# Rotary grouped-query causal attention followed by a top-1 routed expert feed-forward

A Trainium2 kernel in raw Bass, and a series of changes to it. Each change is traced through the code, then its result is given.

The kernel normalizes eight blocks of 512 tokens, applies rotary embedding, and forms queries, keys and values with TensorE. Queries and keys are split into three bf16 parts that go through DRAM (`qd`, `kd`) into `Qop` and `Kop`, where 72 rows carry all nine part products and rows 96 and 97 carry the negated row maximum. The main loop runs rounds of eleven slots and staggers the maximum, score, exponential, value-product and output stages of 32 (block, group) steps. Routed expert work from `todo`, gathered and scattered by indirect DMA, fills the same slots. `Flow` keeps one queue per engine, and the semaphore marks that `do` and `dma` return order the queues against each other.

## The inputs

The reference program's inputs, by name, type and shape:

~~~text
L0_attn_X: float32 [8, 512, 128]
L0_attn_W_q: float32 [128, 128]
L0_attn_W_k: float32 [32, 128]
L0_attn_W_v: float32 [32, 128]
L0_attn_W_o: float32 [128, 128]
L0_ffn_centroids: float32 [8, 128]
L0_ffn_gamma: float32 [8, 128]
L0_ffn_beta: float32 [8, 128]
L0_ffn_W1: float32 [8, 512, 128]
L0_ffn_b1: float32 [8, 512]
L0_ffn_W2: float32 [8, 128, 512]
L0_ffn_b2: float32 [8, 128]
~~~

## The kernel

This version passes the check below.

~~~python
from contextlib import ExitStack
import numpy as np
import concourse.bass as bass
from concourse import mybir
F32 = mybir.dt.float32
BF16 = mybir.dt.bfloat16
I32 = mybir.dt.int32
ALU = mybir.AluOpType
ACT = mybir.ActivationFunctionType
AX = mybir.AxisListType.X
P = 128
NB = 8
NI = 4
NK = NB * NI
S = 512
D = 128
NH = 16
NG = 4
E = 8
F = 512
EPS = 1e-5
SCALE = 1.0 / float(np.sqrt(np.float32(8)))
NT = (NK * P + E * (P - 1)) // P
ROW = 1168
C_W1, C_W2, C_G, C_B, C_B1, C_B2 = 0, 512, 1024, 1025, 1026, 1040
K_ID, K_TRI, K_ONE, K_COS, K_SIN, K_MASK = 0, 128, 256, 512, 768, 1177
K_IE, K_IE8, K_J, K_T, K_P, K_Z, K_TOK = 1024, 1032, 1040, 1072, 1112, 1113, 1145
KW = 1177 + 512
XW = D + 2
NY = NK * P + NT * P
SPLIT = [(a, c) for a in range(3) for c in range(3)]
MROW = 96
class Flow:
    ENGINES = ("sync", "gpsimd", "scalar", "tensor", "vector")
    def __init__(self, nc, ctx):
        self.nc, self.ctx = nc, ctx
        self.queue = {e: [] for e in self.ENGINES}
        self.count, self.sems = {}, {}
        self.waited = {e: {} for e in self.ENGINES}
    def mark(self, sem, step):
        if sem not in self.sems:
            self.sems[sem] = self.ctx.enter_context(self.nc.semaphore(sem))
            self.count[sem] = 0
        self.count[sem] += step
        return sem, self.count[sem]
    def wait(self, eng, after):
        for m in after:
            if m is not None and self.waited[eng].get(m[0], 0) < m[1]:
                self.waited[eng][m[0]] = m[1]
                self.queue[eng].append(lambda e, s=self.sems[m[0]], v=m[1]: e.wait_ge(s, v))
    def do(self, eng, fn, after=(), sem=None, step=1):
        self.wait(eng, after)
        if sem is None:
            self.queue[eng].append(fn)
            return None
        m = self.mark(sem, step)
        self.queue[eng].append(lambda e, s=self.sems[sem]: fn(e).then_inc(s, step))
        return m
    def dma(self, eng, fn, after=(), sem=None):
        return self.do(eng, fn, after, sem, 16)
    def run(self, block):
        for name in self.ENGINES:
            def body(e, q=self.queue[name]):
                for f in q:
                    f(e)
            (block.sync if name == "sync" else block.gpsimd if name == "gpsimd" else block.scalar if name == "scalar"
             else block.tensor if name == "tensor" else block.vector)(body)
def build(nc, X_d, wq_d, wkv_d, wo_d, cen_d, tab_d, cst_d, pad_d, blank_d, out_d):
    with ExitStack() as ctx:
        fl = Flow(nc, ctx)
        do, dma = fl.do, fl.dma
        def sb(name, shape, dt=F32):
            return ctx.enter_context(nc.sbuf_tensor(name, shape, dt))
        def ps(name, shape, dt=F32):
            return ctx.enter_context(nc.psum_tensor(name, shape, dt))
        def dram(name, shape, dt=F32):
            return nc.dram_tensor(name, shape, dt, kind="Internal").ap()
        xs_d = dram("xs_d", (NT * P, XW))
        ys_d = dram("ys_d", (NY, D))
        od = [dram(f"od{b}", (NG, P, S)) for b in range(NB)]
        rd = [dram(f"rd{b}", (P, 64)) for b in range(NB)]
        qd = [dram(f"qd{b}", (P, 3, S), BF16) for b in range(NB)]
        kd = [dram(f"kd{b}", (32, 3, S), BF16) for b in range(NB)]
        cst = sb("cst", [P, KW])
        idf = cst[:, K_ID:K_ID + P]
        idb = sb("idb", [P, P], BF16)
        trib = sb("trib", [P, P], BF16)
        oneb = sb("oneb", [P, P], BF16)
        cosT = cst[:, K_COS:K_COS + 256].rearrange("p (i c) -> p i c", i=NI)
        sinT = cst[:, K_SIN:K_SIN + 256].rearrange("p (i c) -> p i c", i=NI)
        wq = sb("wq", [P, P])
        wkv = sb("wkv", [P, 64])
        wo = sb("wo", [P, P])
        cen = sb("cen", [P, E])
        X = sb("X", [P, NK, D])
        xh = sb("xh", [P, NK, XW])
        xr = sb("xr", [P, NK, D])
        rt = sb("rt", [P, NI, 64])
        xnT = sb("xnT", [P, S])
        xrT = sb("xrT", [P, S])
        qp = sb("qp", [P, 3, S], BF16)
        kp = sb("kp", [P, 3, P], BF16)
        qr = sb("qr", [P, S])
        kr = sb("kr", [P, P])
        Qop = sb("Qop", [P, 2, NH, S], BF16)
        Kop = sb("Kop", [P, 2, NG, S], BF16)
        V = sb("V", [P, NK, NG, 32])
        PT = [sb(f"PT{i}", [P, 4 * 1280]) for i in range(2)]
        st1, st2 = sb("st1", [P, NK, 6]), sb("st2", [P, NK, 6])
        mv1, mv2 = sb("mv1", [P, NK, 2]), sb("mv2", [P, NK, 2])
        rs1, rs2, nb2 = (sb(n, [P, NK]) for n in ("rs1", "rs2", "nb2"))
        mx = sb("mx", [P, 2, 4, NI])
        nm = sb("nm", [P, 2, 2, 4, NI], BF16)
        mT = sb("mT", [32, 2, P], BF16)
        O = sb("O", [P, 2, S])
        den = sb("den", [P, S])
        rc = sb("rc", [P, 64])
        attT = sb("attT", [P, 2, S])
        xrf = xr[:, :, :].rearrange("p k d -> p (k d)")
        wt = [sb(f"wt{i}", [P, ROW])[:, :] for i in range(2)] + [xrf[:, 0:ROW]]
        xt = [sb(f"xt{i}", [P, XW])[:, :] for i in range(2)] + [xrf[:, ROW:ROW + XW]]
        tid = sb("tid", [P, 3], I32)
        hT = sb("hT", [P, 2, P])
        h1 = sb("h1", [P, 2, 4, P])
        yt = sb("yt", [P, 2, D])
        sc = sb("sc", [P, NK, E])
        smx, sam, alpha, ea = (sb(n, [P, NK]) for n in ("smx", "sam", "alpha", "ea"))
        eq, oh, tot, incl = (sb(n, [P, NK, E]) for n in ("eq", "oh", "tot", "incl"))
        ohb = sb("ohb", [P, NK, E], BF16)
        cmpn = sb("cmpn", [P, E, 32])
        ntl, tend, tst = (sb(n, [P, E]) for n in ("ntl", "tend", "tst"))
        cmpt = sb("cmpt", [P, NT, E])
        et = sb("et", [P, NT])
        posf = sb("posf", [P, NK])
        posi = sb("posi", [P, NK], I32)
        widx = sb("widx", [P, NT], I32)
        MX = [ps(f"MX{i}", [P, 512]) for i in range(2)]
        SC = [ps(f"SC{i}", [P, 512]) for i in range(2)]
        PV = ps("PV", [P, 512])
        MI = [ps(f"MI{i}", [P, 512]) for i in range(3)]
        banks = {"next": 0, "free": [[], [], []], "held": [False] * 3}
        pending = []
        clock = [0]
        def later(slots, fn):
            if clock[0] == 0:
                fn()
            else:
                pending.append((clock[0] + slots, len(pending), fn))
        def tick():
            clock[0] += 1
            while any(p[0] <= clock[0] for p in pending):
                first_pending()
        def first_pending():
            p = min(pending, key=lambda x: x[0])
            pending.remove(p)
            p[2]()
        def misc():
            k = banks["next"] % 3
            banks["next"] += 1
            while banks["held"][k]:
                first_pending()
            banks["held"][k] = True
            return k
        def release(k, mark):
            banks["held"][k] = False
            banks["free"][k] = [mark]
        mi_free = banks["free"]
        def load_x(b):
            return dma("sync", lambda e: e.dma_start(
                X[:, NI * b:NI * b + NI, :], X_d[b].rearrange("(i p) d -> p i d", p=P)), sem=f"l_x{b}")
        def load_pad(u):
            dma("sync", lambda e: e.dma_start(
                Kop[72:P, u, :, :].bitcast(F32).rearrange("p g s -> p (g s)"), pad_d[:, 0:1024]), sem=f"pad{u}")
            return dma("sync", lambda e: e.dma_start(
                Qop[72:P, u, :, :].bitcast(F32).rearrange("p h s -> p (h s)"), pad_d[:, 1024:5120]), sem=f"pad{u}")
        x_in = [load_x(0)]
        l_c = dma("sync", lambda e: e.dma_start(cst[:, :], cst_d), sem="l_cst")
        for t, s in ((wkv, wkv_d), (wq, wq_d), (cen, cen_d), (wo, wo_d)):
            l_w = dma("sync", lambda e, t=t, s=s: e.dma_start(t[:, :], s), sem="l_w")
        x_in += [load_x(1), load_x(2)]
        pads = [load_pad(0)]
        x_in += [load_x(b) for b in range(3, NB)]
        consts = None
        for t, k in ((idb, K_ID), (trib, K_TRI), (oneb, K_ONE)):
            consts = do("scalar", lambda e, t=t, k=k: e.activation(t[:, :], cst[:, k:k + P], ACT.Copy),
                        [l_c], "consts")
        z_v = do("gpsimd", lambda e: e.memset(V[:, :, :, :], 1.0), sem="clr")
        do("gpsimd", lambda e: e.memset(xh[:, :, D + 1], 0.0), sem="clr")
        z_tok = do("gpsimd", lambda e: e.tensor_copy(xh[:, :, D], cst[:, K_TOK:K_TOK + NK]), [l_c], sem="clr")
        st = {}
        def stats(which, b0, b1):
            dst, mv = (st1, mv1) if which == 1 else (st2, mv2)
            ks = range(NI * b0, NI * b1)
            for k in ks:
                src = X[:, k, :] if which == 1 else xh[:, k, 0:D]
                a = do("vector", lambda e, k=k, src=src: e.bn_stats(dst[:, k, :], src),
                       [x_in[k // NI] if which == 1 else st["n", k // NI]], "v_ln")
            for k in ks:
                a2 = do("vector", lambda e, k=k: e.bn_aggr(mv[:, k, :], dst[:, k, :]), [a], "v_ln")
            if which == 1:
                invert(1, b0, b1, a2)
            st["mv", which] = a2
        def invert(which, b0, b1, after):
            mv, rs = (mv1, rs1) if which == 1 else (mv2, rs2)
            r = rs[:, NI * b0:NI * b1]
            a = do("vector", lambda e: e.tensor_scalar(r, mv[:, NI * b0:NI * b1, 1], EPS, None, ALU.add), [after],
                   "v_ln")
            a = do("scalar", lambda e: e.activation(r, r, ACT.Sqrt), [a], "a_ln")
            a = do("vector", lambda e: e.reciprocal(r, r), [a], "v_ln")
            if which == 2:
                a = do("vector", lambda e: e.scalar_tensor_tensor(
                    out=nb2[:, NI * b0:NI * b1], in0=mv[:, NI * b0:NI * b1, 0], scalar=-1.0, in1=r, op0=ALU.mult,
                    op1=ALU.mult), [a], "v_ln")
            for b in range(b0, b1):
                st["rs", which, b] = a
        def stats2(b):
            stats(2, b, b + 1)
        def rstd2():
            invert(2, 0, NB, st["mv", 2])
        def norm(b):
            for k in range(NI * b, NI * b + NI):
                st["n", b] = do("vector", lambda e, k=k: e.tensor_scalar(
                    xh[:, k, 0:D], X[:, k, :], mv1[:, k, 0:1], rs1[:, k:k + 1], ALU.subtract, ALU.mult),
                    [st["rs", 1, b]], "v_ln")
        def residual(b):
            k0 = NI * b
            st["xs", b] = do("gpsimd", lambda e: e.tensor_tensor(
                X[:, k0:k0 + NI, :], X[:, k0:k0 + NI, :], xh[:, k0:k0 + NI, 0:D], ALU.add), [st["n", b]], "g_xs")
        def renorm(b):
            for k in range(NI * b, NI * b + NI):
                st["h", b] = do("scalar", lambda e, k=k: e.activation(
                    xh[:, k, 0:D], xh[:, k, 0:D], ACT.Identity, bias=nb2[:, k:k + 1], scale=rs2[:, k:k + 1]),
                    [st["rs", 2, b], st["r", b], st["xs", b], st["xnTp", b]], "a_xh")
        def router_in(b):
            k0, m = NI * b, misc()
            for i in range(NI):
                t = do("tensor", lambda e, i=i: e.transpose(MI[m][:, i * P:i * P + P], xh[:, k0 + i, 0:D], idf),
                       [l_c, st["n", b]] + mi_free[m], "p_xnT")
            st["xnTp", b] = t
            def read():
                st["xnTc"] = do("scalar", lambda e: e.activation(xnT[:, :], MI[m][:, :], ACT.Copy),
                                [t, st.get("xnT")], "a_xnT")
                release(m, st["xnTc"])
            later(1, read)
        def router(b):
            k0, m = NI * b, misc()
            for i in range(NI):
                t = do("tensor", lambda e, i=i: e.matmul(MI[m][:, i * E:i * E + E], xnT[:, i * P:i * P + P],
                                                         cen[:, :], start=True, stop=True),
                       [st["xnTc"], l_w] + mi_free[m], "p_sc")
            st["xnT"] = t
            def read():
                st["sc"] = do("vector", lambda e: e.tensor_copy(
                    sc[:, k0:k0 + NI, :], MI[m][:, 0:NI * E].rearrange("p (i c) -> p i c", i=NI)), [t], "v_sc")
                release(m, st["sc"])
            later(1, read)
        def rope(b, eng):
            v = xh[:, NI * b:NI * b + NI, 0:D].rearrange("p i (c two) -> p i c two", two=2)
            xe, xo = v[:, :, :, 0], v[:, :, :, 1]
            lo, hi = xr[:, NI * b:NI * b + NI, 0:64], xr[:, NI * b:NI * b + NI, 64:128]
            sem = "v_rope" if eng == "vector" else "g_rope"
            w = [st["n", b], l_c, st.get("rt")]
            do(eng, lambda e: e.tensor_tensor(lo, xe, cosT, ALU.mult), w, sem)
            a = do(eng, lambda e: e.tensor_tensor(rt[:, :, :], xo, sinT, ALU.mult), w, sem)
            a = do(eng, lambda e: e.tensor_tensor(lo, lo, rt[:, :, :], ALU.subtract), [a], sem)
            do(eng, lambda e: e.tensor_tensor(hi, xe, sinT, ALU.mult), sem=sem)
            a = do(eng, lambda e: e.tensor_tensor(rt[:, :, :], xo, cosT, ALU.mult), [a], sem)
            a = do(eng, lambda e: e.tensor_tensor(hi, hi, rt[:, :, :], ALU.add), [a], sem)
            st["r", b] = st["rt"] = a
        def project_in(b):
            m = misc()
            for i in range(NI):
                t = do("tensor", lambda e, i=i: e.transpose(MI[m][:, i * P:i * P + P], xr[:, NI * b + i, :], idf),
                       [l_c, st["r", b]] + mi_free[m], "p_xrT")
            st["xrTp", b] = t
            def read():
                st["xrTc"] = do("scalar", lambda e: e.activation(xrT[:, :], MI[m][:, :], ACT.Copy),
                                [t, st.get("xrT")], "a_xrT")
                release(m, st["xrTc"])
            later(1, read)
        def project_v(b):
            k0, m = NI * b, misc()
            for i in range(NI):
                t = do("tensor", lambda e, i=i: e.matmul(MI[m][:, i * 32:i * 32 + 32], xrT[:, i * P:i * P + P],
                                                         wkv[:, 32:64], start=True, stop=True),
                       [st["xrTc"], l_w] + mi_free[m], "p_q")
            st["xrT"] = t
            def read():
                st["V", b] = do("vector", lambda e: e.tensor_copy(
                    V[:, k0:k0 + NI, :, 0:8], MI[m][:, 0:P].rearrange("p (i g d) -> p i g d", i=NI, g=NG)),
                    [t, z_v], "v_v")
                release(m, st["V", b])
            later(1, read)
        def project(b, key):
            m = misc()
            part, rem, n = (qp, qr, S) if key == "q" else (kp, kr, P)
            src = MI[m][:, 0:n]
            if key == "q":
                t = do("tensor", lambda e: e.matmul(src, wq[:, :], xrT[:, :], start=True, stop=True),
                       [st["xrTc"], l_w] + mi_free[m], "p_q")
            else:
                for c in range(NI):
                    t = do("tensor", lambda e, c=c: e.matmul(
                        MI[m][32 * c:32 * c + 32, 0:P], wkv[:, 0:32], xrT[:, c * P:c * P + P], start=True, stop=True),
                        [st["xrTc"], l_w] + mi_free[m], "p_q")
            st["xrT"] = t
            def part0():
                a = do("scalar", lambda e: e.activation(part[:, 0, :], src, ACT.Copy), [t, st.get(key)], "a_sp")
                later(1, lambda: rest1(a))
            def rest1(a):
                v = do("vector", lambda e: e.tensor_tensor(rem[:, :], src, part[:, 0, :], ALU.subtract),
                       [a, st.get((key, "r"))], "v_sp")
                release(m, v)
                later(1, lambda: part1(v))
            def part1(v):
                a = do("scalar", lambda e: e.activation(part[:, 1, :], rem[:, :], ACT.Copy), [v], "a_sp")
                later(1, lambda: part2(a))
            def part2(a):
                v = do("vector", lambda e: e.tensor_tensor(part[:, 2, :], rem[:, :], part[:, 1, :], ALU.subtract),
                       [a], "v_sp")
                st[key, "r"] = v
                if key == "q":
                    st[key] = dma("sync", lambda e: e.dma_start(qd[b], qp[:, :, :]), [v], "st_q")
                else:
                    for c in range(NI):
                        st[key] = dma("sync", lambda e, c=c: e.dma_start(
                            kd[b][:, :, c * P:c * P + P], kp[32 * c:32 * c + 32, :, :]), [v], "st_k")
            later(1, part0)
        def operands(b):
            u = b % 2
            free = [pads[u]] + [st.get(("scored", b - 2, g)) for g in range(NG)]
            for r, (a, c) in enumerate(SPLIT):
                dma("sync", lambda e, r=r, a=a: e.dma_start(
                    Qop[8 * r:8 * r + 8, u, :, :], qd[b][:, a, :].rearrange("(h d) t -> d h t", d=8)),
                    [st["q"]] + free, f"ld_op{u}")
                st["op", b] = dma("sync", lambda e, r=r, c=c: e.dma_start(
                    Kop[8 * r:8 * r + 8, u, :, :], kd[b][:, c, :].rearrange("(g d) t -> d g t", d=8)),
                    [st["k"]] + free, f"ld_op{u}")
        def route():
            seq = lambda fn, after=(), eng="vector": do(eng, fn, list(after), "v_rt")
            bc = lambda a: a.unsqueeze(2).to_broadcast([P, NK, E])
            kc = lambda o, n: cst[:, o:o + n]
            a = seq(lambda e: e.tensor_reduce(smx[:, :], sc[:, :, :], AX, ALU.max), [st["sc"], l_c])
            x = do("scalar", lambda e: e.activation(ea[:, :], smx[:, :], ACT.Exp, scale=-1.0), [a], "a_al")
            a = seq(lambda e: e.tensor_tensor(eq[:, :, :], sc[:, :, :], bc(smx[:, :]), ALU.is_equal), [a])
            a = seq(lambda e: e.scalar_tensor_tensor(
                out=eq[:, :, :], in0=eq[:, :, :], scalar=-8.0,
                in1=kc(K_IE8, E).unsqueeze(1).to_broadcast([P, NK, E]), op0=ALU.mult, op1=ALU.add), [a])
            a = seq(lambda e: e.tensor_reduce(sam[:, :], eq[:, :, :], AX, ALU.min), [a])
            a = seq(lambda e: e.tensor_tensor(oh[:, :, :], kc(K_IE, E).unsqueeze(1).to_broadcast([P, NK, E]),
                                              bc(sam[:, :]), ALU.is_equal), [a])
            a = seq(lambda e: e.tensor_copy(ohb[:, :, :], oh[:, :, :]), [a])
            m = misc()
            flat = ohb[:, :, :].rearrange("p k c -> p (k c)")
            do("tensor", lambda e: e.matmul(MI[m][:, 0:256], trib[:, :], flat, start=True, stop=True),
               [a, consts] + mi_free[m], "p_rt")
            t = do("tensor", lambda e: e.matmul(MI[m][:, 256:512], oneb[:, :], flat, start=True, stop=True),
                   sem="p_rt")
            a = seq(lambda e: e.tensor_scalar(ea[:, :], ea[:, :], 1.0, None, ALU.add), [x])
            st["alpha"] = seq(lambda e: e.reciprocal(alpha[:, :], ea[:, :]), [a])
            a = seq(lambda e: e.tensor_copy(tot[:, :, :], MI[m][:, 256:512].rearrange("p (k c) -> p k c", c=E)), [t])
            for c in range(E):
                a2 = seq(lambda e, c=c: e.tensor_tensor_scan(incl[:, :, c], tot[:, :, c], kc(K_Z, NK), 0.0, ALU.add,
                                                             ALU.add), [a])
            a = seq(lambda e: e.tensor_tensor(
                cmpn[:, :, :], incl[:, NK - 1, :].unsqueeze(2).to_broadcast([P, E, 32]),
                kc(K_J, 32).unsqueeze(1).to_broadcast([P, E, 32]), ALU.is_gt), [a2])
            a = seq(lambda e: e.tensor_reduce(ntl[:, :], cmpn[:, :, :], AX, ALU.add), [a])
            a = seq(lambda e: e.tensor_tensor_scan(tend[:, :], ntl[:, :], kc(K_Z, E), 0.0, ALU.add, ALU.add), [a])
            a3 = seq(lambda e: e.tensor_tensor(tst[:, :], tend[:, :], ntl[:, :], ALU.subtract), [a])
            a = seq(lambda e: e.tensor_tensor(incl[:, :, :], incl[:, :, :], tot[:, :, :], ALU.subtract), [a2])
            a = seq(lambda e: e.scalar_tensor_tensor(
                out=incl[:, :, :], in0=tst[:, :].unsqueeze(1).to_broadcast([P, NK, E]), scalar=float(P),
                in1=incl[:, :, :], op0=ALU.mult, op1=ALU.add), [a, a3])
            a = seq(lambda e: e.tensor_tensor(incl[:, :, :], MI[m][:, 0:256].rearrange("p (k c) -> p k c", c=E),
                                              incl[:, :, :], ALU.add), [a])
            release(m, a)
            a = seq(lambda e: e.tensor_tensor(incl[:, :, :], incl[:, :, :], oh[:, :, :], ALU.mult), [a])
            a = seq(lambda e: e.tensor_reduce(posf[:, :], incl[:, :, :], AX, ALU.add), [a])
            st["pos"] = seq(lambda e: e.tensor_copy(posi[:, :], posf[:, :]), [a])
            a = seq(lambda e: e.tensor_tensor(
                cmpt[:, :, :], kc(K_T, NT).unsqueeze(2).to_broadcast([P, NT, E]),
                tend[:, :].unsqueeze(1).to_broadcast([P, NT, E]), ALU.is_ge), [a3])
            a = seq(lambda e: e.tensor_reduce(et[:, :], cmpt[:, :, :], AX, ALU.add), [a])
            a = seq(lambda e: e.tensor_scalar(et[:, :], et[:, :], float(E - 1), float(P), ALU.min, ALU.mult), [a])
            a = seq(lambda e: e.tensor_scalar(et[:, :], et[:, :], kc(K_P, 1), None, ALU.add), [a])
            st["widx"] = seq(lambda e: e.tensor_copy(widx[:, :], et[:, :]), [a])
        def weights(t):
            st["wt", t] = dma("gpsimd", lambda e: e.indirect_dma_start(
                out=wt[t % 3], out_offset=None, in_=tab_d,
                in_offset=bass.IndirectOffsetOnAxis(ap=widx[:, t:t + 1], axis=0)),
                [st["widx"], st.get(("y", t - 3)), st["xrTp", 2]], f"ld_wt{t % 3}")
        def scatter(k):
            st["scat"] = dma("gpsimd", lambda e: e.indirect_dma_start(
                out=xs_d, out_offset=bass.IndirectOffsetOnAxis(ap=posi[:, k:k + 1], axis=0),
                in_=xh[:, k, :], in_offset=None),
                [st["pos"], zero_x, z_tok, st["h", k // NI]], "scat")
        def load_tile(t):
            st["xt", t] = dma("sync", lambda e: e.dma_start(xt[t % 3], xs_d[t * P:t * P + P, :]),
                              [st["scat"], st.get(("xT", t - 3)), st.get(("tid", t - 3)), st["xrTp", 2]], f"ld_xt{t % 3}")
        def ffn_in(t):
            m = misc()
            p = do("tensor", lambda e: e.transpose(MI[m][:, 0:P], xt[t % 3][:, 0:D], idf), [st["xt", t]] + mi_free[m],
                   "p_xT")
            st["xT", t] = p
            w = wt[t % 3]
            def read():
                st["hT", t] = do("vector", lambda e: e.tensor_scalar(
                    hT[:, t % 2, :], MI[m][:, 0:P], w[:, C_G:C_G + 1], w[:, C_B:C_B + 1], ALU.mult, ALU.add),
                    [p, st["wt", t], st.get(("h", t - 2, "mm"))], "v_hT")
                release(m, st["hT", t])
                st["tid", t] = do("vector", lambda e: e.tensor_copy(
                    tid[:, t % 3:t % 3 + 1], xt[t % 3][:, D:D + 1]), [st.get(("yst", t - 3))], "v_tid")
            later(1, read)
        def ffn_up(t):
            m, w = misc(), wt[t % 3]
            for c in range(4):
                p = do("tensor", lambda e, c=c: e.matmul(
                    MI[m][:, c * P:c * P + P], w[:, C_W1 + c * P:C_W1 + c * P + P], hT[:, t % 2, :],
                    start=True, stop=True), [st["hT", t], st["wt", t]] + mi_free[m], "p_h")
            st["h", t, "mm"] = p
            def read():
                for c in range(4):
                    a = do("scalar", lambda e, c=c: e.activation(
                        h1[:, t % 2, c, :], MI[m][:, c * P:c * P + P], ACT.Relu, bias=w[:, C_B1 + c:C_B1 + c + 1]),
                        [p, st.get(("ymm", t - 2))], "a_h")
                release(m, a)
                st["hh", t] = a
            later(1, read)
        def ffn_down(t):
            m, w = misc(), wt[t % 3]
            for c in range(4):
                p = do("tensor", lambda e, c=c: e.matmul(
                    MI[m][:, 0:D], h1[:, t % 2, c, :], w[:, C_W2 + c * P:C_W2 + c * P + P], start=(c == 0),
                    stop=(c == 3)), [st["hh", t]] + mi_free[m], "p_y")
            st["ymm", t] = p
            def read():
                st["y", t] = do("vector", lambda e: e.tensor_tensor(
                    yt[:, t % 2, :], MI[m][:, 0:D], w[:, C_B2:C_B2 + D], ALU.add),
                    [p, st.get(("yst", t - 2))], "v_y")
                release(m, st["y", t])
            later(1, read)
        def ffn_out(t):
            st["yst", t] = dma("gpsimd", lambda e: e.indirect_dma_start(
                out=ys_d, out_offset=bass.IndirectOffsetOnAxis(ap=tid[:, t % 3:t % 3 + 1], axis=0),
                in_=yt[:, t % 2, :], in_offset=None), [st["y", t], st["tid", t]], f"st_y{t % 2}")
            if t + 3 < NT:
                weights(t + 3)
                load_tile(t + 3)
        mxn, scn = [0], [0]
        mx_free, sc_free = [None, None], [None, None]
        def max_units(n):
            b, g = n // NG, n % NG
            u, q = b % 2, n % 2
            def unit(i, hs):
                def emit():
                    k = mxn[0] % 2
                    mxn[0] += 1
                    w = (i + 1) * P
                    for j, h in enumerate(hs):
                        t = do("tensor", lambda e, j=j, h=h: e.matmul(
                            MX[k][:, j * w:j * w + w], Qop[0:MROW, u, 4 * g + h, i * P:i * P + P],
                            Kop[0:MROW, u, g, 0:w], start=True, stop=True), [st["op", b], mx_free[k]], "p_mx")
                    for j, h in enumerate(hs):
                        a = do("vector", lambda e, j=j, h=h: e.tensor_tensor_reduce(
                            MX[k][:, j * w:j * w + w], MX[k][:, j * w:j * w + w], cst[:, K_MASK + S - w:K_MASK + S], 1.0, -3e38,
                            ALU.add, ALU.max, mx[:, q, h, i:i + 1]), [t, st.get(("nm", n - 2))], "v_mx")
                    mx_free[k] = st["mx", n] = a
                return emit
            return ([unit(3, [h]) for h in range(4)] + [unit(2, [h]) for h in range(4)]
                    + [unit(1, [0, 1]), unit(1, [2, 3]), unit(0, [0, 1, 2, 3])])
        def max_split(n):
            q = n % 2
            a = do("vector", lambda e: e.tensor_scalar(nm[:, q, 0, :, :], mx[:, q, :, :], -1.0, None, ALU.mult),
                   [st["mx", n], st.get(("mTp", n - 2))], "v_nm")
            st["nm", n] = do("vector", lambda e: e.scalar_tensor_tensor(
                out=nm[:, q, 1, :, :], in0=mx[:, q, :, :], scalar=-1.0, in1=nm[:, q, 0, :, :], op0=ALU.mult,
                op1=ALU.subtract), [a], "v_nm")
        def max_rows(n):
            b, g = n // NG, n % NG
            u, q, m = b % 2, n % 2, misc()
            pt = MI[m][:, :].bitcast(BF16)
            t = st["mTp", n] = do("tensor", lambda e: e.transpose(
                pt[0:32, 0:P], nm[:, q, :, :, :].rearrange("p a h i -> p (a h i)"), idb[:, :]),
                [st["nm", n], consts] + mi_free[m], "p_mT")
            def read():
                a = do("scalar", lambda e: e.activation(mT[:, q, :], pt[0:32, 0:P], ACT.Copy),
                       [t, st.get(("m", n - 2))], "a_mT")
                release(m, a)
                for r in range(2):
                    st["m", n] = dma("sync", lambda e, r=r: e.dma_start(
                        Qop[MROW + r:MROW + r + 1, u, 4 * g:4 * g + 4, :].rearrange("p h (i s) -> p (h i) s", s=P),
                        mT[16 * r:16 * r + 16, q, :]),
                        [a, st.get(("scored", b - 2, g)), pads[u]], f"ld_m{q}")
            later(1, read)
        OFF = [0, 2048, 2048 + 1536, 2048 + 1536 + 1024]
        def score_units(n):
            b, g = n // NG, n % NG
            u, q = b % 2, n % 2
            def unit(j, hs, last):
                def emit():
                    k = scn[0] % 2
                    scn[0] += 1
                    w = S - j * P
                    o = OFF[j] + hs[0] * w
                    t = do("tensor", lambda e: e.matmul(
                        SC[k][:, 0:w * len(hs)].rearrange("p (h s) -> p h s", s=w),
                        Kop[:, u, g, j * P:j * P + P], Qop[:, u, 4 * g + hs[0]:4 * g + hs[0] + len(hs), j * P:S],
                        start=True, stop=True), [st["m", n], st["op", b], sc_free[k]], "p_sc2")
                    st["scored", b, g] = t
                    sc_free[k] = do("scalar", lambda e: e.activation(
                        PT[q][:, o:o + w * len(hs)], SC[k][:, 0:w * len(hs)], ACT.Exp, scale=SCALE),
                        [t, st.get(("pv", n - 2))], "a_ex")
                    if last:
                        blk = PT[q][:, OFF[j]:OFF[j] + 4 * w].rearrange("p (h s) -> p h s", s=w)[:, :, 0:P]
                        st["P", n, j] = do("gpsimd", lambda e: e.affine_select(
                            out=blk, in_=blk, compare_op=ALU.is_ge, fill=0.0, base=0,
                            pattern=[[0, 4], [1, P]], channel_multiplier=-1), [sc_free[k]], "g_mask")
                return emit
            return ([unit(0, [h], h == 3) for h in range(4)] + [unit(1, [h], h == 3) for h in range(4)]
                    + [unit(2, [0, 1], False), unit(2, [2, 3], True), unit(3, [0, 1, 2, 3], True)])
        def pv_units(n):
            b, g = n // NG, n % NG
            q = n % 2
            def unit(j):
                def emit():
                    w = S - j * P
                    for h in range(4):
                        t = do("tensor", lambda e, h=h: e.matmul(
                            PV[32 * h:32 * h + 32, j * P:S], V[:, NI * b + j, g, :],
                            PT[q][:, OFF[j] + h * w:OFF[j] + h * w + w], start=(j == 0), stop=(j == 3),
                            skip_group_check=True),
                            [st["P", n, j], st["V", b], st.get(("O", n - 1))], "p_pv")
                    st["pv", n] = t
                    if j == 3:
                        def read():
                            st["O", n] = do("scalar", lambda e: e.activation(O[:, q, :], PV[:, :], ACT.Copy),
                                            [t, st.get(("Ot", n - 2))], "a_O")
                        later(1, read)
                return emit
            return [unit(j) for j in range(4)]
        def heads(n):
            b, g = n // NG, n % NG
            u = b % 2
            st["Ot", n] = dma("sync", lambda e: e.dma_start(od[b][g], O[:, n % 2, :]), [st["O", n]], f"st_o{n % 2}")
            if g == NG - 1:
                done = [st["Ot", n], st["Ot", n - 1]]
                for g2 in range(NG):
                    src = od[b][g2].rearrange("(h c) (j t) -> h c j t", c=32, t=64)[:, 8, :, :]
                    st["rc", b] = dma("sync", lambda e, src=src, g2=g2: e.dma_start(
                        rc[32 * g2:32 * g2 + 32, :], src), done + [st.get(("rd", b - 1))], "ld_rc")
                for g2 in range(NG):
                    src = od[b][g2].rearrange("(h c) s -> h c s", c=32)[:, 0:8, :]
                    st["att", b] = dma("sync", lambda e, src=src, g2=g2: e.dma_start(
                        attT[32 * g2:32 * g2 + 32, u, :], src), done + [st.get(("wo", b - 2))], f"ld_att{u}")
        def invert_sums(b):
            r = do("vector", lambda e: e.reciprocal(rc[:, :], rc[:, :]), [st["rc", b]], "v_rd")
            st["rd", b] = dma("sync", lambda e: e.dma_start(rd[b], rc[:, :]), [r], "st_rd")
            src = rd[b].rearrange("(k j) t -> k (j t)", j=8).unsqueeze(1).to_broadcast([NH, 8, S])
            st["den", b] = dma("sync", lambda e: e.dma_start(den[:, :], src), [st["rd", b], st.get(("attn", b - 1))],
                               "ld_den")
        def mix(b):
            u = b % 2
            c = st["attn", b] = do("vector", lambda e: e.tensor_tensor(
                attT[:, u, :], attT[:, u, :], den[:, :], ALU.mult), [st["att", b], st["den", b]], "v_att")
            def product():
                m = misc()
                for i in range(NI):
                    t = do("tensor", lambda e, i=i: e.matmul(MI[m][:, i * P:i * P + P], attT[:, u, i * P:i * P + P],
                                                             wo[:, :], start=True, stop=True),
                           [c, l_w] + mi_free[m], "p_wo")
                st["wo", b] = t
                later(1, lambda: add(m, t))
            def add(m, t):
                xv = X[:, NI * b:NI * b + NI, :].rearrange("p i d -> p (i d)")
                st["acc", b] = do("vector", lambda e: e.tensor_tensor(xv, MI[m][:, :], xv, ALU.add),
                                  [t, st["xs", b]], "v_acc")
                release(m, st["acc", b])
            later(2, product)
        def load_y(b):
            st["yg", b] = dma("sync", lambda e: e.dma_start(
                xh[:, NI * b:NI * b + NI, 0:D], ys_d[b * S:b * S + S, :].rearrange("(i p) d -> p i d", p=P)),
                [st["yst", NT - 1], st["yst", NT - 2], st["scat"]], f"ld_yg{b}")
        def finish(b):
            for i in range(NI):
                k = NI * b + i
                a = do("vector", lambda e, k=k, i=i: e.scalar_tensor_tensor(
                    out=X[:, k, :], in0=xh[:, k, 0:D], scalar=alpha[:, k:k + 1], in1=X[:, k, :], op0=ALU.mult,
                    op1=ALU.add), [st["yg", b], st["alpha"], st["acc", b]], "v_fin")
            st["fin", b] = a
            st["out"] = dma("sync", lambda e: e.dma_start(
                out_d[b].rearrange("(i p) d -> p i d", p=P), X[:, NI * b:NI * b + NI, :]), [a], "st_out")
        NS = NB * NG
        stats(1, 0, 1)
        norm(0)
        rope(0, "vector")
        residual(0)
        project_in(0)
        project(0, "k")
        project(0, "q")
        project_v(0)
        operands(0)
        pads.append(load_pad(1))
        zero_x = dma("sync", lambda e: e.dma_start(xs_d, blank_d), sem="zx")
        stats(1, 1, NB)
        for b in range(1, NB):
            norm(b)
            if b < 3:
                rope(b, "gpsimd")
                residual(b)
        router_in(0)
        router(0)
        clock[0] = 1
        todo = []
        def first():
            for t in range(3):
                weights(t)
                load_tile(t)
        for t in range(NT + 1):
            if t < NT:
                todo.append(lambda t=t: ffn_in(t))
            if t > 0:
                todo.append(lambda t=t: ffn_down(t - 1))
            if t < NT:
                todo.append(lambda t=t: ffn_up(t))
            if t > 0:
                todo.append(lambda t=t: ffn_out(t - 1))
        side = {}
        def at(r, s, fn, *a):
            side.setdefault((r, s), []).append(lambda: fn(*a))
        for b in range(NB):
            at(0, b + 2, stats2, b)
        at(1, 1, rstd2)
        for b in range(3, NB):
            at(b - 3, 1, rope, b, "gpsimd")
            at(b - 3, 1, residual, b)
        for b, (r, s) in enumerate([(1, 9), (2, 3), (2, 8), (3, 3), (3, 9), (4, 8), (5, 6), (6, 4)]):
            at(r, s, renorm, b)
        for b in range(1, NB):
            r, s = (0, 3) if b == 1 else (b // 2, 2 + 4 * (b % 2))
            at(r, s, router_in, b)
            at(r, s + 2, router, b)
            r = max(4 * b - 4, 1)
            at(r, 1, project_in, b)
            at(r, 3, project, b, "k")
            at(r, 5, project, b, "q")
            at(r, 7, project_v, b)
        at(4, 4, route)
        for k in range(NK):
            at(5 + (4 + k // 2) // 11, (4 + k // 2) % 11, scatter, k)
        at(6, 10, first)
        for b in range(1, NB):
            side.setdefault((max(4 * b - 2, 2), 8), []).append(lambda b=b: operands(b))
        FIRST, LAST = 7, NS + 2
        per = len(todo) / (11 * (LAST - FIRST))
        owed = 0.0
        for r in range(NS + 6):
            mxu = max_units(r) if r < NS else []
            scu = score_units(r - 2) if 0 <= r - 2 < NS else []
            pvu = pv_units(r - 3) if 0 <= r - 3 < NS else []
            for s in range(11):
                tick()
                if s == 1 and 0 <= r - 1 < NS:
                    max_rows(r - 1)
                if s < len(scu):
                    scu[s]()
                if s < len(mxu):
                    mxu[s]()
                if s % 3 == 0 and pvu:
                    pvu[s // 3]()
                if s == 2 and 0 <= r - 4 < NS:
                    heads(r - 4)
                if s == 9 and 0 <= r - 4 < NS and (r - 4) % NG == NG - 1:
                    invert_sums((r - 4) // NG)
                if s == 5 and 0 <= r - 5 < NS and (r - 5) % NG == NG - 1:
                    mix((r - 5) // NG)
                for f in side.get((r, s), []):
                    f()
                if r >= FIRST:
                    owed += per
                    while owed >= 1 and todo:
                        todo.pop(0)()
                        owed -= 1
                        if not todo:
                            for b in range(NB):
                                load_y(b)
            if r < NS:
                max_split(r)
            if not todo and r >= FIRST:
                for b in range(NB):
                    if ("fin", b) not in st and ("acc", b) in st:
                        finish(b)
        while todo or pending:
            tick()
            if todo:
                todo.pop(0)()
                if not todo:
                    for b in range(NB):
                        load_y(b)
        for b in range(NB):
            if ("fin", b) not in st:
                finish(b)
        fl.wait("sync", [st["out"], st["yst", NT - 1], st["yst", NT - 2], st["scat"], zero_x,
                         st["q"], st["k"], pads[1]])
        fl.run(ctx.enter_context(nc.Block()))
def kernel(**inputs):
    import concourse.bacc as bacc
    from concourse.bass_utils import run_bass_kernel_spmd
    a = {k[3:]: np.asarray(v) for k, v in inputs.items()}
    f32 = np.float32
    tab = np.zeros((E, P, ROW), f32)
    tab[:, :, C_W1:C_W1 + F] = a["ffn_W1"].transpose(0, 2, 1)
    tab[:, :, C_W2:C_W2 + F] = a["ffn_W2"].transpose(0, 2, 1).reshape(E, 4, P, D).transpose(0, 2, 1, 3).reshape(E, P, F)
    tab[:, :, C_G] = a["ffn_gamma"]
    tab[:, :, C_B] = a["ffn_beta"]
    tab[:, :, C_B1:C_B1 + 4] = a["ffn_b1"].reshape(E, 4, P).transpose(0, 2, 1)
    tab[:, :, C_B2:C_B2 + D] = a["ffn_b2"][:, None, :]
    cst = np.zeros((P, KW), f32)
    p = np.arange(P)
    cst[:, K_ID:K_ID + P] = np.eye(P)
    cst[:, K_MASK + S - P:K_MASK + S] = np.where(p[None, :] > p[:, None], -1e30, 0.0)
    cst[:, K_TRI:K_TRI + P] = p[:, None] < p[None, :]
    cst[:, K_ONE:K_ONE + P] = 1.0
    theta = (f32(1.0) / f32(10000.0) ** (np.arange(64, dtype=f32) / f32(64))).astype(f32)
    ang = np.arange(S, dtype=f32)[:, None] * theta[None, :]
    for k, fn in ((K_COS, np.cos), (K_SIN, np.sin)):
        cst[:, k:k + 256] = fn(ang).astype(f32).reshape(NI, P, 64).transpose(1, 0, 2).reshape(P, 256)
    cst[:, K_IE:K_IE + E] = np.arange(E)
    cst[:, K_IE8:K_IE8 + E] = np.arange(E) + 8
    cst[:, K_J:K_J + 32] = np.arange(32) * P
    cst[:, K_T:K_T + NT] = np.arange(NT)
    cst[:, K_P] = p
    cst[:, K_TOK:K_TOK + NK] = np.arange(NK)[None, :] * P + p[:, None]
    pad = np.zeros((P - 72, 5120), f32)
    pad[MROW - 72:MROW - 70, 0:1024].view(np.uint32)[:] = 0x3F803F80
    blank = np.zeros((NT * P, XW), f32)
    blank[:, D] = NK * P + np.arange(NT * P)
    arrays = {
        "X": a["attn_X"],
        "wq": a["attn_W_q"].T,
        "wkv": np.concatenate([a["attn_W_k"], a["attn_W_v"]]).T,
        "wo": a["attn_W_o"].T,
        "cen": a["ffn_centroids"].T,
        "tab": tab.reshape(E * P, ROW),
        "cst": cst,
        "pad": pad,
        "blank": blank,
    }
    arrays = {"in_" + k: np.ascontiguousarray(v) for k, v in arrays.items()}
    nc = bacc.Bacc("TRN2", target_bir_lowering=False, num_devices=1)
    args = [nc.dram_tensor(k, v.shape, mybir.dt.from_np(v.dtype), kind="ExternalInput").ap() for k, v in arrays.items()]
    out = nc.dram_tensor("out", (NB, S, D), F32, kind="ExternalOutput").ap()
    build(nc, *args, out)
    r = run_bass_kernel_spmd(nc, [arrays], core_ids=[0])
    return r.results[0]["out"]
~~~

## The check

Each version is built for the chip and then run in the instruction-level simulator with its race detector on. The run must end, and the outputs must be finite and agree with the reference within bounds. A version can fail by a data race (a PSUM bank conflict among them), a semaphore race, a deadlock, NaN or inf, wrong values, a read of memory that it has not written, or a refusal by the build. The simulator fills memory that was never written with NaN and refuses most reads of bytes that still belong to an earlier tile.

## Change 1, to the kernel above

~~~diff
--- before.py
+++ after.py
@@ -545,14 +545,11 @@
             st["Ot", n] = dma("sync", lambda e: e.dma_start(od[b][g], O[:, n % 2, :]), [st["O", n]], f"st_o{n % 2}")
             if g == NG - 1:
                 done = [st["Ot", n], st["Ot", n - 1]]
-                for g2 in range(NG):
-                    src = od[b][g2].rearrange("(h c) (j t) -> h c j t", c=32, t=64)[:, 8, :, :]
-                    st["rc", b] = dma("sync", lambda e, src=src, g2=g2: e.dma_start(
-                        rc[32 * g2:32 * g2 + 32, :], src), done + [st.get(("rd", b - 1))], "ld_rc")
-                for g2 in range(NG):
-                    src = od[b][g2].rearrange("(h c) s -> h c s", c=32)[:, 0:8, :]
-                    st["att", b] = dma("sync", lambda e, src=src, g2=g2: e.dma_start(
-                        attT[32 * g2:32 * g2 + 32, u, :], src), done + [st.get(("wo", b - 2))], f"ld_att{u}")
+                o = od[b].rearrange("g (h c) s -> (g h) c s", c=32)
+                st["rc", b] = dma("sync", lambda e: e.dma_start(
+                    rc[:, :], o[:, 8, :].rearrange("k (j t) -> k j t", t=64)), done + [st.get(("rd", b - 1))], "ld_rc")
+                st["att", b] = dma("sync", lambda e: e.dma_start(attT[:, u, :], o[:, 0:8, :]),
+                                   done + [st.get(("wo", b - 2))], f"ld_att{u}")
         def invert_sums(b):
             r = do("vector", lambda e: e.reciprocal(rc[:, :], rc[:, :]), [st["rc", b]], "v_rd")
             st["rd", b] = dma("sync", lambda e: e.dma_start(rd[b], rc[:, :]), [r], "st_rd")
~~~

The change replaces the per-group loads of `rc` and `attT` in `heads` with one DMA each, reading `od[b]` through a view that merges group and head. Two things are to be checked: whether the merged view `o` delivers its rows in the partition order that `rc` and `attT` had before, and whether the waits in `done` cover all four group stores into `od[b]` that each single load now reads.

`od[b]` is a DRAM tensor of shape (4, 128, 512). A head step of 32 rows is 16,384 elements and a group step is 65,536, four head steps, so `(g h)` is one axis k = 4*g + h with 16 entries. `o[:, 8, :]` split as `k (j t) -> k j t` delivers 16 by 8 runs of 64, and run (k, j) fills row 8*k + j of `rc`. The removed loop filled row 32*g2 + 8*h + j, which is the same number. `o[:, 0:8, :]` fills row 8*k + c of `attT`, equal to 32*g2 + 8*h + c. The order holds.

With n = 4*b + 3, the stores for n and n - 2 count on `st_o1`, those for n - 1 and n - 3 on `st_o0`. `mark` returns a running total, so the two waits in `done` ask for every increment of all four stores. The next store on either semaphore stands behind these waits on the sync queue and cannot supply a missing increment. All four groups have landed before either load is issued.

Verdict: it passes the check.

Result: the version passed the check.

## Change 2, to the kernel above

~~~diff
--- before.py
+++ after.py
@@ -28,7 +28,6 @@
 KW = 1177 + 512
 XW = D + 2
 NY = NK * P + NT * P
-SPLIT = [(a, c) for a in range(3) for c in range(3)]
 MROW = 96
 class Flow:
     ENGINES = ("sync", "gpsimd", "scalar", "tensor", "vector")
@@ -79,8 +78,8 @@
         ys_d = dram("ys_d", (NY, D))
         od = [dram(f"od{b}", (NG, P, S)) for b in range(NB)]
         rd = [dram(f"rd{b}", (P, 64)) for b in range(NB)]
-        qd = [dram(f"qd{b}", (P, 3, S), BF16) for b in range(NB)]
-        kd = [dram(f"kd{b}", (32, 3, S), BF16) for b in range(NB)]
+        qd = [dram(f"qd{b}", (3, P, S), BF16) for b in range(NB)]
+        kd = [dram(f"kd{b}", (3, 32, S), BF16) for b in range(NB)]
         cst = sb("cst", [P, KW])
         idf = cst[:, K_ID:K_ID + P]
         idb = sb("idb", [P, P], BF16)
@@ -320,22 +319,28 @@
                        [a], "v_sp")
                 st[key, "r"] = v
                 if key == "q":
-                    st[key] = dma("sync", lambda e: e.dma_start(qd[b], qp[:, :, :]), [v], "st_q")
+                    st[key] = dma("sync", lambda e: e.dma_start(qd[b].rearrange("a n t -> n a t"), qp[:, :, :]), [v],
+                                  "st_q")
                 else:
                     for c in range(NI):
                         st[key] = dma("sync", lambda e, c=c: e.dma_start(
-                            kd[b][:, :, c * P:c * P + P], kp[32 * c:32 * c + 32, :, :]), [v], "st_k")
+                            kd[b].rearrange("a n t -> n a t")[:, :, c * P:c * P + P], kp[32 * c:32 * c + 32, :, :]),
+                            [v], "st_k")
             later(1, part0)
         def operands(b):
             u = b % 2
             free = [pads[u]] + [st.get(("scored", b - 2, g)) for g in range(NG)]
-            for r, (a, c) in enumerate(SPLIT):
-                dma("sync", lambda e, r=r, a=a: e.dma_start(
-                    Qop[8 * r:8 * r + 8, u, :, :], qd[b][:, a, :].rearrange("(h d) t -> d h t", d=8)),
-                    [st["q"]] + free, f"ld_op{u}")
-                st["op", b] = dma("sync", lambda e, r=r, c=c: e.dma_start(
-                    Kop[8 * r:8 * r + 8, u, :, :], kd[b][:, c, :].rearrange("(g d) t -> d g t", d=8)),
-                    [st["k"]] + free, f"ld_op{u}")
+            k = kd[b].rearrange("a (d g) t -> (a d) (g t)", d=8)
+            q = qd[b].rearrange("a (d h) t -> (a d) (h t)", d=8)
+            ko = Kop[:, u, :, :].rearrange("p g t -> p (g t)")
+            qo = Qop[:, u, :, :].rearrange("p h t -> p (h t)")
+            for j in range(3):
+                for o, i, n in ((24 * j, 8 * j, 24 - 8 * j), (24 * j + 24 - 8 * j, 0, 8 * j)):
+                    if n:
+                        dma("sync", lambda e, o=o, i=i, n=n: e.dma_start(ko[o:o + n, :], k[i:i + n, :]),
+                            [st["k"]] + free, f"ld_op{u}")
+                st["op", b] = dma("sync", lambda e, j=j: e.dma_start(qo[24 * j:24 * j + 24, :], q), [st["q"]] + free,
+                                  f"ld_op{u}")
         def route():
             seq = lambda fn, after=(), eng="vector": do(eng, fn, list(after), "v_rt")
             bc = lambda a: a.unsqueeze(2).to_broadcast([P, NK, E])
~~~

The change stores `qd` and `kd` part-first and fills `Qop` and `Kop` with fewer DMAs that read the channels as `(d h)` and `(d g)`. Two things are to be checked: whether the rotated `ko` pieces against the repeated `qo` block form all nine part pairs, and whether the channel order produced through `wq` and `wkv` is the order that `operands` reads.

`k` and `q` each have 24 rows, row 8*a + d for part a. For j = 0, `ko` rows 0 to 23 take `k` 0 to 23. For j = 1, rows 24 to 39 take 8 to 23 and rows 40 to 47 take 0 to 7. For j = 2, rows 48 to 55 take 16 to 23 and rows 56 to 71 take 0 to 15. `qo` repeats parts 0, 1, 2 each time, so they meet key parts 0, 1, 2, then 1, 2, 0, then 2, 0, 1. All nine pairs are formed.

The partition of `qp` is a column of `wq`, and the host still passes `a["attn_W_q"].T`. In that order channel 8*h + d is dimension d of head h, which the kernel above read as `(h d)`. The new view `a (d h) t` reads channel 16*d + h. For head 0, row d takes channel 16*d, which is dimension 0 of head 2*d. For key group 0, row d takes channel 4*d: heads 0, 0, 1, 1, 2, 2, 3, 3, dimensions 0 and 4 in turn.

Each score mixes channels of different heads, while `V` and `wo` keep the old head order. The attention output is finite but wrong.

Verdict: it gives wrong values.

Result: the version gave wrong values.

~~~text
output 0 (8, 512, 128): relative error 8.999e-01 (under 2e-2 is asked for); farthest at (3, 78, 49): -9.993728637695312 for 4.510374069213867
~~~

## Change 3, on top of change 1

~~~diff
--- before.py
+++ after.py
@@ -28,7 +28,6 @@
 KW = 1177 + 512
 XW = D + 2
 NY = NK * P + NT * P
-SPLIT = [(a, c) for a in range(3) for c in range(3)]
 MROW = 96
 class Flow:
     ENGINES = ("sync", "gpsimd", "scalar", "tensor", "vector")
@@ -79,8 +78,8 @@
         ys_d = dram("ys_d", (NY, D))
         od = [dram(f"od{b}", (NG, P, S)) for b in range(NB)]
         rd = [dram(f"rd{b}", (P, 64)) for b in range(NB)]
-        qd = [dram(f"qd{b}", (P, 3, S), BF16) for b in range(NB)]
-        kd = [dram(f"kd{b}", (32, 3, S), BF16) for b in range(NB)]
+        qd = [dram(f"qd{b}", (3, P, S), BF16) for b in range(NB)]
+        kd = [dram(f"kd{b}", (3, 32, S), BF16) for b in range(NB)]
         cst = sb("cst", [P, KW])
         idf = cst[:, K_ID:K_ID + P]
         idb = sb("idb", [P, P], BF16)
@@ -324,18 +323,23 @@
                 else:
                     for c in range(NI):
                         st[key] = dma("sync", lambda e, c=c: e.dma_start(
-                            kd[b][:, :, c * P:c * P + P], kp[32 * c:32 * c + 32, :, :]), [v], "st_k")
+                            kd[b].rearrange("a n t -> n a t")[:, :, c * P:c * P + P], kp[32 * c:32 * c + 32, :, :]),
+                            [v], "st_k")
             later(1, part0)
         def operands(b):
             u = b % 2
             free = [pads[u]] + [st.get(("scored", b - 2, g)) for g in range(NG)]
-            for r, (a, c) in enumerate(SPLIT):
-                dma("sync", lambda e, r=r, a=a: e.dma_start(
-                    Qop[8 * r:8 * r + 8, u, :, :], qd[b][:, a, :].rearrange("(h d) t -> d h t", d=8)),
-                    [st["q"]] + free, f"ld_op{u}")
-                st["op", b] = dma("sync", lambda e, r=r, c=c: e.dma_start(
-                    Kop[8 * r:8 * r + 8, u, :, :], kd[b][:, c, :].rearrange("(g d) t -> d g t", d=8)),
-                    [st["k"]] + free, f"ld_op{u}")
+            k = kd[b].rearrange("a (d g) t -> (a d) (g t)", d=8)
+            q = qd[b].rearrange("a (d h) t -> (a d) (h t)", d=8)
+            ko = Kop[:, u, :, :].rearrange("p g t -> p (g t)")
+            qo = Qop[:, u, :, :].rearrange("p h t -> p (h t)")
+            for j in range(3):
+                for o, i, n in ((24 * j, 8 * j, 24 - 8 * j), (24 * j + 24 - 8 * j, 0, 8 * j)):
+                    if n:
+                        dma("sync", lambda e, o=o, i=i, n=n: e.dma_start(ko[o:o + n, :], k[i:i + n, :]),
+                            [st["k"]] + free, f"ld_op{u}")
+                st["op", b] = dma("sync", lambda e, j=j: e.dma_start(qo[24 * j:24 * j + 24, :], q), [st["q"]] + free,
+                                  f"ld_op{u}")
         def route():
             seq = lambda fn, after=(), eng="vector": do(eng, fn, list(after), "v_rt")
             bc = lambda a: a.unsqueeze(2).to_broadcast([P, NK, E])
@@ -487,11 +491,9 @@
                 a = do("scalar", lambda e: e.activation(mT[:, q, :], pt[0:32, 0:P], ACT.Copy),
                        [t, st.get(("m", n - 2))], "a_mT")
                 release(m, a)
-                for r in range(2):
-                    st["m", n] = dma("sync", lambda e, r=r: e.dma_start(
-                        Qop[MROW + r:MROW + r + 1, u, 4 * g:4 * g + 4, :].rearrange("p h (i s) -> p (h i) s", s=P),
-                        mT[16 * r:16 * r + 16, q, :]),
-                        [a, st.get(("scored", b - 2, g)), pads[u]], f"ld_m{q}")
+                st["m", n] = dma("sync", lambda e: e.dma_start(
+                    Qop[MROW:MROW + 2, u, 4 * g:4 * g + 4, :].rearrange("p h (i s) -> p (h i) s", s=P), mT[:, q, :]),
+                    [a, st.get(("scored", b - 2, g)), pads[u]], f"ld_m{q}")
             later(1, read)
         OFF = [0, 2048, 2048 + 1536, 2048 + 1536 + 1024]
         def score_units(n):
@@ -734,8 +736,9 @@
     blank[:, D] = NK * P + np.arange(NT * P)
     arrays = {
         "X": a["attn_X"],
-        "wq": a["attn_W_q"].T,
-        "wkv": np.concatenate([a["attn_W_k"], a["attn_W_v"]]).T,
+        "wq": a["attn_W_q"].reshape(NH, 8, D).transpose(2, 1, 0).reshape(D, P),
+        "wkv": np.concatenate([a["attn_W_k"].reshape(NG, 8, D).transpose(2, 1, 0).reshape(D, 32),
+                               a["attn_W_v"].T], axis=1),
         "wo": a["attn_W_o"].T,
         "cen": a["ffn_centroids"].T,
         "tab": tab.reshape(E * P, ROW),
~~~

The change makes `qd` and `kd` part-first, permutes the `wq` and `wkv` columns on the host, and merges the loads in `operands` and `max_rows`. Two things are to be checked: whether the store from `qp` into `qd[b]` puts each part and channel where `operands` reads it, and whether the permuted columns yield the `(d h)` and `(d g)` order for queries and keys.

`qd[b]` now has shape (3, 128, 512), while the line `dma("sync", lambda e: e.dma_start(qd[b], qp[:, :, :]), [v], "st_q")` is unchanged and `qp` is [128, 3, 512]. Both sides hold 196,608 elements, and the DMA pairs them in flat order, as `max_rows` does with 32 rows against 2 by 16. Channel n, part a of `qp` therefore lands in flat row 3*n + a of `qd[b]`.

`operands` reads part a, channel n at flat row 128*a + n. Row 1, read as part 0 of channel 1, holds part 1 of channel 0. Row 128, read as part 1 of channel 0, holds part 2 of channel 42. The two numbers agree only for (a, n) = (0, 0) and (2, 127), so 382 of 384 rows are misplaced.

The host columns are right: `transpose(2, 1, 0)` puts query column 16*d + h and key column 4*d + g where the views expect them, and `kd` is stored through `a n t -> n a t`. Correct keys meet scrambled queries in every score, so the attention values are wrong.

Verdict: it gives wrong values.

Result: the version gave wrong values.

~~~text
output 0 (8, 512, 128): relative error 8.872e-01 (under 2e-2 is asked for); farthest at (2, 38, 123): 3.4851698875427246 for -10.955533981323242
~~~
